# A change to a kernel

A Trainium2 kernel in raw Bass. Each change is traced through the code before it is run; then its result is given, and at the end why.

## The inputs

The reference program's inputs, by name, type and shape:

~~~text
x: float32 [16, 112, 112, 96]
L0_conv_qkv_w: float32 [96, 288]
L0_conv_qkv_b: float32 [288]
L0_conv_proj_w: float32 [96, 96]
L0_conv_proj_b: float32 [96]
L0_conv_rel_bias: float32 [169, 3]
L0_conv_ln1_g: float32 [96]
L0_conv_ln1_b: float32 [96]
L0_conv_ln2_g: float32 [96]
L0_conv_ln2_b: float32 [96]
L0_conv_fc1_w: float32 [96, 384]
L0_conv_fc1_b: float32 [384]
L0_conv_fc2_w: float32 [384, 96]
L0_conv_fc2_b: float32 [96]
L1_conv_dw_kernel: float32 [3, 3, 1, 96]
L1_conv_dw_bias: float32 [96]
L1_conv_pw_kernel: float32 [1, 1, 96, 96]
L1_conv_pw_bias: float32 [96]
L1_conv_gamma: float32 [96]
L1_conv_beta: float32 [96]
L1_conv_moving_mean: float32 [96]
L1_conv_moving_var: float32 [96]
~~~

## The kernel

This version passes the check below. Parts that the changes do not touch are left out, as marked.

~~~python
from contextlib import ExitStack
import numpy as np
import concourse.bass as bass
from concourse import mybir
ALU = mybir.AluOpType
ACT = mybir.ActivationFunctionType
F32 = mybir.dt.float32
AX_X = mybir.AxisListType.X
WS, SHIFT = 7, 3
NT = WS * WS
HW, C, HEADS = 112, 96, 3
HD = C // HEADS
NWIN = HW // WS
TOK = WS * HW
PT_ = WS * NWIN
HALF = TOK // 2
HID = 4 * C
MC = HID // 128
PAIRS = NWIN // 2
GROUPS = [(0, 3), (3, 3), (6, 2)]
HEAD_ORDER = ((0, 1, 2), (2, 0, 1))
HALVES = ((0, 4), (4, 3))
SCALE = float(HD) ** -0.5
LN_EPS, BN_EPS = 1e-4, 1e-3
MASKED = -100.0
MAP_W = HW + 2
AREA = 10
AREAS = 5
TOP_ROWS, LOW_ROWS = 5, 2
LOOP_FIRST = 5
UNROLL = 4
def swin_conv_kernel(nc, x, qkv_w, qkv_b, proj_w, proj_b, rel_bias_rt, ln1_g, ln1_b, ln2_g, ln2_b,
                     fc1_w, fc1_b, fc2_w, fc2_b, dw_kernel, dw_bias, pw_kernel, pw_bias, gamma, beta,
                     moving_mean, moving_var, eye, rolled_eye, mask, head_blocks, out):
    B = x.shape[0]
    NS = B * NWIN
    LOOPS = (NS - 2 - LOOP_FIRST) // UNROLL
    x_chunks = x.rearrange("b h (c j) f -> (b h c) (j f)", j=WS)
    out_rows = out.rearrange("b h w f -> (b h) w f")
    def nth(strip, tiles, tile):
        if isinstance(strip, int) and strip > NS - 1:
            return tiles * NS
        return tiles * strip + tile + 1
    def wait(eng, sem, count):
        if isinstance(count, int) and count <= 0:
            return
        eng.wait_ge(sem, count)
    def has(strip):
        return not isinstance(strip, int) or 0 <= strip < NS
    def start(value, most):
        if isinstance(value, int):
            return value
        return nc.s_assert_within(value, 0, most,
                                  skip_runtime_bounds_check_because="it follows from the strip's number")
    def steps(eng, step, first=-2):
        for t in range(first, LOOP_FIRST):
            step(t, t % UNROLL)
        with eng.Fori(0, LOOPS) as it:
            for u in range(UNROLL):
                step(it * UNROLL + (LOOP_FIRST + u), (LOOP_FIRST + u) % UNROLL)
        for t in range(LOOP_FIRST + UNROLL * LOOPS, NS + 3):
            step(t, t % UNROLL)
    def is_zero(value, period):
        return 1 - (value + period - 1) // period
    def area_of_strip(s):
        k = s % NWIN
        own = k % 2 + (k + 1) // NWIN + is_zero(s % (2 * NWIN), 2 * NWIN) * 3 \
            + is_zero((s + NWIN) % (2 * NWIN), 2 * NWIN) * 4
        return own * AREA
# ... lines 70 to 74 left out
    with ExitStack() as ctx:
        def sb(name, *shape):
            return ctx.enter_context(nc.sbuf_tensor(name, list(shape), F32))
        def sem(name):
            return ctx.enter_context(nc.semaphore(name))
# ... lines 80 to 90 left out
        bqkv = sb("bqkv", C, 3)
        bfc1 = sb("bfc1", 128, MC)
        minus_half = sb("minus_half", 128, WS)
        x_in = sb("x_in", PT_, 4, WS, C)
        xn = sb("xn", PT_, WS, C)
        x1 = sb("x1", PT_, WS, C)
        x1n = sb("x1n", PT_, WS, C)
        o_tile = sb("o_tile", HW, 2, WS, C)
        xT = sb("xT", C, NWIN, 2, 64)
        qT = sb("qT", C, TOK + 16)
        kbd = sb("kbd", C, HEADS + 1, TOK)
        prob = sb("prob", 128, PAIRS * HEADS, 64)
        vbd = sb("vbd", 128, 2, NWIN * C + HD)
        probT = sb("probT", 128, 4, 3, 128)
# ... lines 105 to 109 left out
        smax = sb("smax", 128, PAIRS * HEADS)
        ssum = sb("ssum", 128, PAIRS * HEADS)
        srec = sb("srec", 128, PAIRS * HEADS)
        ln = [{name: sb(f"{name}{i}", PT_, *shape) for name, shape in
               (("stats", (WS, 6)), ("sum", (WS,)), ("diff", (WS,)), ("dev", (WS,)), ("between", (WS,)),
                ("within", (WS,)), ("minus_mean", (WS,)), ("var_eps", (WS,)), ("rstd", (WS,)))} for i in (1, 2)]
        bank = [ctx.enter_context(nc.psum_tensor(f"bank{i}", [128, 512], F32)) for i in range(8)]
        const_loaded, rows_loaded = sem("const_loaded"), sem("rows_loaded")
        bias_loaded, bias_doubled, row_moved = sem("bias_loaded"), sem("bias_doubled"), sem("row_moved")
        pool_cleared, dve_set, pe_set, pool_set = sem("pool_cleared"), sem("dve_set"), sem("pe_set"), sem("pool_set")
        x_loaded = [sem(f"x_loaded{i}") for i in range(4)]
        out_stored = [sem(f"out_stored{i}") for i in range(2)]
        xt_psum, q_psum, k_psum, v_psum = sem("xt_psum"), sem("q_psum"), sem("k_psum"), sem("v_psum")
        s_psum, pt_psum, o_psum, proj_psum = sem("s_psum"), sem("pt_psum"), sem("o_psum"), sem("proj_psum")
        x1t_psum, h_psum, y_psum, yt_psum = sem("x1t_psum"), sem("h_psum"), sem("y_psum"), sem("yt_psum")
        pw_psum = sem("pw_psum")
        xt_ready, q_ready, k_ready, exp_done = sem("xt_ready"), sem("q_ready"), sem("k_ready"), sem("exp_done")
        pt_ready, o_ready, x1t_ready = sem("pt_ready"), sem("o_ready"), sem("x1t_ready")
        h_ready, ymap_ready = sem("h_ready"), sem("ymap_ready")
        s_biased, max_ready, sum_done, rec_ready = sem("s_biased"), sem("max_ready"), sem("sum_done"), sem("rec_ready")
        v_ready, y_ready, x1_ready, out_ready = sem("v_ready"), sem("y_ready"), sem("x1_ready"), sem("out_ready")
        stats_done = [sem("stats1_done"), sem("stats2_done")]
        parts_done = [sem("parts1_done"), sem("parts2_done")]
        halves_done = [sem("halves1_done"), sem("halves2_done")]
        ln_ready = [sem("ln1_ready"), sem("ln2_ready")]
        top_done, low_done = sem("top_done"), sem("low_done")
        shifted, p_ready = sem("shifted"), sem("p_ready")
        rstd_done = [sem("rstd1_done"), sem("rstd2_done")]
        xn_ready, x1n_ready = sem("xn_ready"), sem("x1n_ready")
        bias0 = hT[:, 0, 0:HEADS * NT]
        maskt = hT[:, 1, 0:4 * NT].rearrange("p (a b m) -> p a b m", a=2, b=2)
        pw_raw = hT[0:C, 2, 0:C]
# ... lines 142 to 148 left out
        inv_row, var_eps, row_a, row_b, pw_row, std_row, mh_row = (scratch[:, i * C:(i + 1) * C] for i in range(7))
        block = ctx.enter_context(nc.Block())
        @block.sync
        def _(sp):
# ... lines 153 to 167 left out
            def load(t, phase):
                s = t + 3
                if not has(s):
                    return
                slot = (phase + 3) % UNROLL
                wait(sp, x1_ready, nth(t - 1, 2, 1))
                image, k = s // NWIN, s % NWIN
                first = (image * HW + k * WS + SHIFT) * NWIN
                wrapped = (image * HW + (k + 1) % NWIN * WS) * NWIN
                top = (WS - SHIFT) * NWIN
                dst = x_in[:, slot].rearrange("p j f -> p (j f)")
                sp.dma_start(dst[0:top], x_chunks[bass.ds(start(first, B * HW * NWIN - top), top)]).then_inc(x_loaded[slot], 16)
                sp.dma_start(dst[top:PT_], x_chunks[bass.ds(start(wrapped, B * HW * NWIN - (PT_ - top)), PT_ - top)]).then_inc(x_loaded[slot], 16)
            def store(t, phase):
                i = t - 3
                if not has(i):
                    return
                slot = phase % 2
                wait(sp, out_ready, nth(i, 2, 1))
                image, k = i // NWIN, (i + 1) % NWIN
                top = image * HW + k * WS + 2
                low = image * HW + (k + 1) % NWIN * WS
                for row, at, n in ((top, 0, TOP_ROWS), (low, TOP_ROWS, LOW_ROWS)):
                    sp.dma_start(out_rows[bass.ds(start(row, B * HW - n), n)].rearrange("r w f -> w r f"),
                                 o_tile[:, slot, at:at + n]).then_inc(out_stored[slot], 16)
            def step(t, phase):
                load(t, phase)
                store(t, phase)
            sp.wait_ge(pool_cleared, 1)
            side = 2 * WS - 1
            for jx in range(WS):
                for ry in range(WS):
                    n = jx * WS + ry
                    src = rel_bias_rt[:, WS - 1 - jx:side - jx, WS - 1 - ry:side - ry]
                    sp.dma_start(bias0[n:n + 1], src).then_inc(bias_loaded, 16)
            load(-3, 1)
            load(-2, 2)
            sp.wait_ge(bias_loaded, 16 * NT)
            sp.dma_start(bias0[64:64 + NT], bias0[0:NT]).then_inc(bias_doubled, 16)
            sp.wait_ge(dve_set, 6)
            sp.dma_start(wproj[C:C + 1], proj_row).then_inc(row_moved, 16)
            sp.wait_ge(dve_set, 12)
            sp.dma_start(wpw[C:C + 1], pw_row).then_inc(row_moved, 16)
            steps(sp, step, first=-1)
            stores = [(NS + 1) // 2, NS // 2]
            sp.wait_ge(out_stored[1], 32 * stores[0])
            sp.wait_ge(out_stored[0], 32 * stores[1])
        @block.tensor
        def _(pe):
# ... lines 217 to 228 left out
            pe.wait_ge(row_moved, 32)
            pe.wait_ge(pool_cleared, 2)
            def scores(t):
                if not has(t):
                    return
                wait(pe, q_ready, nth(t, 2, 1))
                wait(pe, k_ready, nth(t, 2, 1))
                for g, (first, n) in enumerate(GROUPS):
                    if g == 0:
                        wait(pe, xt_ready, nth(t + 1, 2, 1))
                    elif g == 1:
                        wait(pe, out_ready, nth(t - 4, 2, 0))
                    else:
                        wait(pe, ymap_ready, nth(t - 2, 2, 1))
                    for p in range(n):
                        for side in range(2):
                            w = 2 * (first + p) + side
                            mm = pe.matmul(bank[g][64 * side:64 * side + 64, p * HEADS * NT:(p + 1) * HEADS * NT],
                                           qT[:, w * NT:w * NT + 64],
                                           kbd[:, 1 - (first + p) % 2:4 - (first + p) % 2, w * NT:(w + 1) * NT],
                                           start=True, stop=True)
                    mm.then_inc(s_psum, 1)
            def queries_keys(t):
                if not has(t + 1):
                    return
                wait(pe, xt_ready, nth(t + 1, 2, 1))
                for u in range(2):
                    if u == 0:
                        wait(pe, out_ready, nth(t - 4, 2, 1))
                    else:
                        wait(pe, ymap_ready, nth(t - 2, 2, 0))
                    pe.matmul(bank[3 + u][0:C, 0:HALF], wqkv[:, 0:C], xT[:, 8 * u:8 * u + 8, 0, 0:NT],
                              start=True, stop=True).then_inc(q_psum, 1)
                for u in range(2):
                    if u == 0:
                        wait(pe, x1_ready, nth(t - 1, 2, 0))
                    else:
                        wait(pe, o_ready, nth(t - 1, 2, 1))
                    pe.matmul(bank[5 + u][0:C, 0:HALF], wqkv[:, C:2 * C], xT[:, 8 * u:8 * u + 8, 0, 0:NT],
                              start=True, stop=True).then_inc(k_psum, 1)
            def values(t, tiles):
                if not has(t + 1):
                    return
                for i in tiles:
                    if i < 2:
                        wait(pe, s_biased, nth(t, 3, i + 1))
                    else:
                        wait(pe, q_ready, nth(t + 1, 2, i - 2))
                    for j in range(4):
                        w = 4 * i + j
                        mm = pe.matmul(bank[1 + i][:, j * C:(j + 1) * C], xT[:, w], wqkv[:, 2 * C:3 * C],
                                       start=True, stop=True)
                    mm.then_inc(v_psum, 1)
            def turn_x1(t):
                if not has(t - 1):
                    return
                wait(pe, x1n_ready, nth(t - 1, 1, 0))
                for i, (js, b) in enumerate(((range(0, 4), 7), (range(4, 7), 0))):
                    if i == 0:
                        wait(pe, x1_ready, nth(t - 1, 2, 1))
                    else:
                        wait(pe, s_biased, nth(t, 3, 0))
                    for a, j in enumerate(js):
                        mm = pe.transpose(bank[b][0:C, a * PT_:(a + 1) * PT_], x1n[:, j, :], ident[0:PT_, 0:PT_])
                    mm.then_inc(x1t_psum, 1)
            def mlp(t):
                if not has(t - 1):
                    return
                for i in range(2 * MC):
                    half, m = i // MC, i % MC
                    first, n = ((0, 4), (4, 3))[half]
                    if m == 0:
                        wait(pe, x1t_ready, nth(t - 1, 2, half))
                    if i < 2:
                        wait(pe, k_ready, nth(t + 1, 2, i))
                    elif i == 2:
                        wait(pe, x1t_ready, nth(t - 1, 2, 0))
                    else:
                        wait(pe, h_ready, nth(t - 1, 6, i - 3))
                    pe.matmul(bank[5 + i % 3][:, 0:n * PT_], w1[:, m * 128:(m + 1) * 128],
                              x1T[:, first * PT_:(first + n) * PT_], start=True, stop=True).then_inc(h_psum, 1)
                for half, (first, n) in enumerate(((0, 4), (4, 3))):
                    wait(pe, h_ready, nth(t - 1, 6, 3 * half + 2))
                    if half == 0:
                        wait(pe, x1t_ready, nth(t - 1, 2, 1))
                    else:
                        wait(pe, v_ready, nth(t + 1, 4, 0))
                    for a in range(n):
                        j = first + a
                        for m in range(MC):
                            mm = pe.matmul(bank[half][0:PT_, a * C:(a + 1) * C], hT[:, m, j * PT_:(j + 1) * PT_],
                                           w2[:, m, :], start=(m == 0), stop=(m == MC - 1))
                    mm.then_inc(y_psum, 1)
# ... lines 322 to 349 left out
            def attend(t, phase):
                if not has(t):
                    return
                turn_probs(t, 0)
                turn_probs(t, 1)
                turn_probs(t, 2)
                weigh_values(t, phase, 0)
                turn_probs(t, 3)
                for d in range(1, 4):
                    weigh_values(t, phase, d)
            def turn_x(t):
                if not has(t + 2):
                    return
                wait(pe, xn_ready, nth(t + 2, 1, 0))
                for i, (js, perm, b) in enumerate(((range(3, 7), ident[0:PT_, 0:PT_], 7),
                                                   (range(0, 3), roll[:], 0))):
                    if i == 0:
                        wait(pe, h_ready, nth(t - 1, 6, 5))
                    else:
                        wait(pe, y_ready, nth(t - 1, 2, 0))
                    for a, j in enumerate(js):
                        mm = pe.transpose(bank[b][0:C, a * PT_:(a + 1) * PT_], xn[:, j, :], perm)
                    mm.then_inc(xt_psum, 1)
            def pointwise(t):
                if not has(t - 3):
                    return
                wait(pe, top_done, nth(t - 3, 9, 8))
                wait(pe, low_done, nth(t - 3, 9, 8))
                for i, (first, n, b) in enumerate(((0, 4, 1), (4, 3, 3))):
                    if i == 0:
                        wait(pe, y_ready, nth(t - 1, 2, 1))
                    else:
                        wait(pe, pt_ready, nth(t, 4, 1))
                    for a in range(n):
                        mm = pe.matmul(bank[b][0:HW, a * C:(a + 1) * C], acc[:, first + a, :], wpw[:],
                                       start=True, stop=True)
                    mm.then_inc(pw_psum, 1)
            def turn_y(t):
                if not has(t - 1):
                    return
                for i, (first, n, b) in enumerate(((0, 4, 4), (4, 3, 2))):
                    wait(pe, y_ready, nth(t - 1, 2, i))
                    wait(pe, pt_ready, nth(t, 4, i + 2))
                    for a in range(n):
                        mm = pe.transpose(bank[b][0:C, a * PT_:(a + 1) * PT_], x1[:, first + a, :],
                                          ident[0:PT_, 0:PT_])
                    mm.then_inc(yt_psum, 1)
            def project(t):
                if not has(t):
                    return
                wait(pe, o_ready, nth(t, 2, 1))
                for i, (first, n, b) in enumerate(((0, 4, 5), (4, 3, 7))):
                    if i == 1:
                        wait(pe, xt_ready, nth(t + 2, 2, 0))
                    for a in range(n):
                        j = first + a
                        col = j - SHIFT if j >= SHIFT else j - SHIFT + WS
                        mm = pe.matmul(bank[b][0:PT_, a * C:(a + 1) * C],
                                       attnT[:, col * WS:(col + 1) * WS, :], wproj[:],
                                       start=True, stop=True)
                    mm.then_inc(proj_psum, 1)
            def step(t, phase):
                scores(t)
                queries_keys(t)
                values(t, range(0, 3))
                turn_x1(t)
                values(t, range(3, 4))
                mlp(t)
                attend(t, phase)
                turn_x(t)
                pointwise(t)
                turn_y(t)
                project(t)
            steps(pe, step)
        @block.scalar
        def _(act):
            act.wait_ge(dve_set, 14)
            act.wait_ge(pool_cleared, 2)
            def exps(t):
                if not has(t):
                    return
                for g, (first, n) in enumerate(GROUPS):
                    wait(act, shifted, nth(t, 3, g))
                    p = prob[:, HEADS * first:HEADS * (first + n), 0:NT]
                    act.activation(p, p, ACT.Exp).then_inc(exp_done, 1)
            def queries_keys(t):
                if not has(t + 1):
                    return
                wait(act, s_psum, nth(t, 3, 2))
                for u in range(2):
                    wait(act, q_psum, nth(t + 1, 2, u))
                    act.activation(qT[:, u * HALF:(u + 1) * HALF], bank[3 + u][0:C, 0:HALF], ACT.Identity,
                                   bias=bqkv[:, 0:1], scale=SCALE).then_inc(q_ready, 1)
                for u in range(2):
                    wait(act, k_psum, nth(t + 1, 2, u))
                    for h in range(HEADS):
                        hp = slice(h * HD, (h + 1) * HD)
                        dst = kbd[hp, h + 1, u * HALF:(u + 1) * HALF]
                        src = bank[5 + u][hp, 0:HALF]
                        if h == HEADS - 1:
                            dst = kbd[hp, 0:4:3, u * HALF:(u + 1) * HALF]
                            src = src.unsqueeze(1).broadcast_to([HD, 2, HALF])
                        last = act.activation(dst, src, ACT.Identity, bias=bqkv[hp, 1:2])
                    last.then_inc(k_ready, 1)
            def x1_turned(t):
                if not has(t - 1):
                    return
                wait(act, h_psum, nth(t - 2, 6, 5))
                for i, (first, n, b) in enumerate(((0, 4, 7), (4, 3, 0))):
                    wait(act, x1t_psum, nth(t - 1, 2, i))
                    act.copy(x1T[:, first * PT_:(first + n) * PT_], bank[b][0:C, 0:n * PT_]).then_inc(x1t_ready, 1)
            def gelus(t):
                if not has(t - 1):
                    return
                wait(act, y_psum, nth(t - 2, 2, 1))
                for i in range(2 * MC):
                    half, m = i // MC, i % MC
                    first, n = ((0, 4), (4, 3))[half]
                    wait(act, h_psum, nth(t - 1, 6, i))
                    act.activation(hT[:, m, first * PT_:(first + n) * PT_], bank[5 + i % 3][:, 0:n * PT_],
                                   ACT.Gelu_apprx_tanh, bias=bfc1[:, m:m + 1]).then_inc(h_ready, 1)
            def probs_turned(t):
                if not has(t):
                    return
                wait(act, o_psum, nth(t - 1, 2, 1))
                for d in range(4):
                    wait(act, pt_psum, nth(t, 4, d))
                    act.copy(probT[:, d].rearrange("p i n -> p (i n)"), bank[(2, 3, 4, 2)[d]][:, 0:384])\
                        .then_inc(pt_ready, 1)
            def attention_out(t):
                if not has(t):
                    return
                wait(act, proj_psum, nth(t - 1, 2, 1))
                far = (WS - SHIFT) * WS
                for u in range(2):
                    wait(act, o_psum, nth(t, 2, u))
                    src = bank[5 + u][0:C, 0:8 * NT].rearrange("p (w n) -> p w n", w=8)
                    dst = attnT[0:C].rearrange("p n w -> p w n")
                    act.copy(dst[:, 8 * u:8 * u + 8, 0:far], src[:, :, 0:far])
                    inner = 8 - u
                    last = act.copy(dst[:, 8 * u + 1:8 * u + 1 + inner, far:], src[:, 0:inner, far:])
                    if u == 1:
                        last = act.copy(dst[:, 0, far:], src[:, 7, far:])
                    last.then_inc(o_ready, 1)
            def x_turned(t):
                if not has(t + 2):
                    return
                wait(act, v_psum, nth(t + 1, 4, 3))
                for i, (first, n, b) in enumerate(((0, 4, 7), (4, 3, 0))):
                    wait(act, xt_psum, nth(t + 2, 2, i))
                    src = bank[b][0:C, 0:n * PT_].rearrange("p (n w) -> p n w", w=NWIN)
                    src = src.unsqueeze(1).broadcast_to([C, 2, n * WS, NWIN])
                    dst = xT[:].rearrange("p w d n -> p d n w")[:, :, first * WS:(first + n) * WS, :]
                    act.copy(dst, src).then_inc(xt_ready, 1)
            def into_map(t, phase):
# ... lines 505 to 515 left out
                for i, ((first, n), b) in enumerate(zip(HALVES, (4, 2))):
                    wait(act, yt_psum, nth(s, 2, i))
                    src = bank[b][0:C, 0:n * PT_].rearrange("p (j r c) -> p j r c", j=n, r=WS)
                    for r0, nr, row in parts:
                        dst = ymap[:, bass.ds(start(row, AREAS * AREA - nr), nr), 1:1 + HW].rearrange("p r (c j) -> p j r c", j=WS)
                        last = act.activation(dst[:, first:first + n], src[:, :, r0:r0 + nr, :], ACT.Relu,
                                              bias=cols[:, 4:5])
                    last.then_inc(ymap_ready, 1)
            def step(t, phase):
                exps(t)
                queries_keys(t)
                x1_turned(t)
                gelus(t)
                probs_turned(t)
                attention_out(t)
                x_turned(t)
                into_map(t, phase)
            steps(act, step)
        @block.vector
        def _(dve):
# ... lines 536 to 572 left out
            def add_bias(t, phase, g):
                if not has(t):
                    return
                first, n = GROUPS[g]
                if g == 0:
                    wait(dve, pt_psum, nth(t - 1, 4, 3))
                wait(dve, s_psum, nth(t, 3, g))
                which = (t % NWIN + 1) // NWIN if phase == UNROLL - 1 else 0
                bias = (table[:, which] if isinstance(which, int) else table[:, bass.ds(start(which, 1), 1)].squeeze(1))
                dst = prob[:, HEADS * first:HEADS * (first + n), 0:NT]
                dve.tensor_tensor(dst,
                                  bank[g][:, 0:n * HEADS * NT].rearrange("p (a m) -> p a m", m=NT),
                                  bias[:, HEADS * first:HEADS * (first + n)],
                                  ALU.add).then_inc(s_biased, 1)
                wait(dve, s_biased, nth(t, 3, g))
                dve.tensor_reduce(smax[:, HEADS * first:HEADS * (first + n)], dst, AX_X, ALU.max)\
                    .then_inc(max_ready, 1)
            def add_up(t, g):
                if not has(t):
                    return
                first, n = GROUPS[g]
                at = slice(HEADS * first, HEADS * (first + n))
                wait(dve, exp_done, nth(t, 3, g))
                p = prob[:, HEADS * first:HEADS * (first + n), 0:NT]
                dve.tensor_reduce(ssum[:, at], p, AX_X, ALU.add).then_inc(sum_done, 1)
                wait(dve, sum_done, nth(t, 3, g))
                dve.reciprocal(srec[:, at], ssum[:, at]).then_inc(rec_ready, 1)
            def tap(t, i):
                c = t - 3
                if not has(c):
                    return
                dy, dx = i // 3 - 1, i % 3
                top = area_below_strip(c) + 1 + dy
                low = top + TOP_ROWS + ((c + 1) % NWIN + 1) // NWIN
                if i == 0:
                    wait(dve, ymap_ready, nth(c + 1, 2, 1))
                    wait(dve, pw_psum, nth(t - 4, 2, 1))
                for row, at, n, done in ((top, 0, TOP_ROWS, top_done), (low, TOP_ROWS, LOW_ROWS, low_done)):
                    src = ymap[:, bass.ds(start(row, AREAS * AREA - n), n), dx:dx + HW]
                    dst = acc[0:C, at:at + n, :]
                    if i == 0:
                        dve.tensor_scalar(dst, src, taps[:, 0:1], None, ALU.mult).then_inc(done, 1)
                    else:
                        wait(dve, done, nth(c, 9, i - 1))
                        dve.scalar_tensor_tensor(out=dst, in0=src, scalar=taps[:, i:i + 1], in1=dst,
                                                 op0=ALU.mult, op1=ALU.add).then_inc(done, 1)
            def values(t, phase, i):
                if not has(t + 1):
                    return
                wait(dve, o_psum, nth(t - 1, 2, 1))
                wait(dve, v_psum, nth(t + 1, 4, i))
                dst = vbd[:, (phase + 1) % 2, 4 * i * C:4 * (i + 1) * C].rearrange("p (w f) -> p w f", w=4)
                dve.tensor_tensor(dst, bank[1 + i][:, 0:4 * C].rearrange("p (w f) -> p w f", w=4), heads[:],
                                  ALU.mult).then_inc(v_ready, 1)
# ... lines 627 to 637 left out
                dve.tensor_scalar(b["minus_mean"][:], b["sum"][:], -0.5, None, ALU.mult)
                dve.scalar_tensor_tensor(out=b["between"][:], in0=b["diff"][:], scalar=0.25, in1=b["diff"][:],
                                         op0=ALU.mult, op1=ALU.mult)
                dve.tensor_scalar(b["within"][:], b["dev"][:], 1.0 / C, eps, ALU.mult, ALU.add)\
                    .then_inc(halves_done[which], 1)
                wait(dve, halves_done[which], nth(s, 1, 0))
                dve.tensor_tensor(b["var_eps"][:], b["between"][:], b["within"][:], ALU.add)\
                    .then_inc(ln_ready[which], 1)
            def norm_x(t, phase):
                if not has(t + 2):
                    return
                slot = (phase + 2) % UNROLL
                wait(dve, xn_ready, nth(t + 1, 1, 0))
                wait(dve, x_loaded[slot], 32 * ((t + 2) // UNROLL + 1))
                norm_stats(0, t + 2, x_in[:, slot], LN_EPS)
            def add_x1(t):
                if not has(t - 1):
                    return
                wait(dve, x1n_ready, nth(t - 1, 1, 0))
                wait(dve, x1_ready, nth(t - 1, 2, 1))
                for i, (first, n) in enumerate(((0, 4), (4, 3))):
                    wait(dve, y_psum, nth(t - 1, 2, i))
                    js = slice(first, first + n)
                    dve.tensor_tensor(x1[:, js], bank[i][0:PT_, 0:n * C].rearrange("p (j f) -> p j f", j=n),
                                      x1[:, js], ALU.add).then_inc(y_ready, 1)
            def outputs(t, phase):
                if not has(t - 3):
                    return
                slot = phase % 2
                wait(dve, out_stored[slot], 32 * ((t - 3) // 2))
                for i, (first, n, b) in enumerate(((0, 4, 1), (4, 3, 3))):
                    wait(dve, pw_psum, nth(t - 3, 2, i))
                    dve.tensor_copy(o_tile[:, slot, first:first + n],
                                    bank[b][0:HW, 0:n * C].rearrange("p (r f) -> p r f", r=n))\
                        .then_inc(out_ready, 1)
            def add_x(t, phase):
                if not has(t):
                    return
                wait(dve, yt_psum, nth(t - 1, 2, 1))
                for i, (first, n, b) in enumerate(((0, 4, 5), (4, 3, 7))):
                    wait(dve, proj_psum, nth(t, 2, i))
                    js = slice(first, first + n)
                    dve.tensor_tensor(x1[:, js], bank[b][0:PT_, 0:n * C].rearrange("p (j f) -> p j f", j=n),
                                      x_in[:, phase, js], ALU.add).then_inc(x1_ready, 1)
                wait(dve, x1_ready, nth(t, 2, 1))
                norm_stats(1, t, x1, LN_EPS)
            def step(t, phase):
                for g in range(3):
                    add_bias(t, phase, g)
                    tap(t, g)
                for g in range(3):
                    add_up(t, g)
                    if g < 2:
                        tap(t, 3 + g)
                for i in range(4):
                    values(t, phase, i)
                    tap(t, 5 + i)
                norm_x(t, phase)
                add_x1(t)
                outputs(t, phase)
                add_x(t, phase)
            steps(dve, step)
        @block.gpsimd
        def _(pool):
            pool.memset(bias0, 0.0).then_inc(pool_cleared, 1)
            pool.memset(mh_row, -0.5)
            pool.memset(minus_half[:], -0.5)
            pool.memset(kbd[:], 0.0)
            pool.memset(prob[:], 0.0)
            pool.memset(vbd[:, :, NWIN * C:], 0.0)
            pool.memset(xT[:], 0.0)
            pool.memset(qT[:, TOK:], 0.0)
            pool.memset(ymap[:], 0.0).then_inc(pool_cleared, 1)
            pool.wait_ge(pool_cleared, 2)
            pool.wait_ge(dve_set, 8)
            pool.tensor_tensor(std_row, var_eps, mh_row, ALU.pow).then_inc(pool_set, 1)
            def shift(t, g):
                if not has(t):
                    return
                first, n = GROUPS[g]
                wait(pool, max_ready, nth(t, 3, g))
                p = prob[:, HEADS * first:HEADS * (first + n), 0:NT]
                m = smax[:, HEADS * first:HEADS * (first + n)].unsqueeze(2).broadcast_to([128, HEADS * n, NT])
                pool.tensor_tensor(p, p, m, ALU.subtract).then_inc(shifted, 1)
            def divide(t, g):
                if not has(t):
                    return
                first, n = GROUPS[g]
                wait(pool, rec_ready, nth(t, 3, g))
                p = prob[:, HEADS * first:HEADS * (first + n), 0:NT]
                r = srec[:, HEADS * first:HEADS * (first + n)].unsqueeze(2).broadcast_to([128, HEADS * n, NT])
                pool.tensor_tensor(p, p, r, ALU.mult).then_inc(p_ready, 1)
            def root(which, s):
                b = ln[which]
                wait(pool, ln_ready[which], nth(s, 1, 0))
                pool.tensor_tensor(b["rstd"][:], b["var_eps"][:], minus_half[0:PT_], ALU.pow)\
                    .then_inc(rstd_done[which], 1)
            def apply(which, dst, src, ready):
                b = ln[which]
                for j in range(WS):
                    last = pool.tensor_scalar(dst[:, j], src[:, j], b["minus_mean"][:, j:j + 1],
                                              b["rstd"][:, j:j + 1], ALU.add, ALU.mult)
                last.then_inc(ready, 1)
            def step(t, phase):
                shift(t, 0)
                shift(t, 1)
                if has(t - 1):
                    root(1, t - 1)
                    wait(pool, x1t_psum, nth(t - 2, 2, 1))
                    wait(pool, rstd_done[1], nth(t - 1, 1, 0))
                shift(t, 2)
                if has(t - 1):
                    apply(1, x1n, x1, x1n_ready)
                divide(t, 0)
                divide(t, 1)
                if has(t + 2):
                    root(0, t + 2)
                    wait(pool, xt_psum, nth(t + 1, 2, 1))
                    wait(pool, rstd_done[0], nth(t + 2, 1, 0))
                divide(t, 2)
                if has(t + 2):
                    apply(0, xn, x_in[:, (phase + 2) % UNROLL], xn_ready)
            steps(pool, step)
_F = "float32"
_BLOCK = "L0_conv_"
_CONV = "L1_conv_"
_INS = ([_BLOCK + n for n in ("qkv_w", "qkv_b", "proj_w", "proj_b", "rel_bias", "ln1_g", "ln1_b", "ln2_g", "ln2_b",
# ... lines 765 to 790 left out
def kernel(**inputs):
# ... lines 792 to 795 left out
    def give(name, a):
        a = np.ascontiguousarray(a)
        arrays[name] = a
        args.append(nc.dram_tensor(name, a.shape, mybir.dt.from_np(a.dtype), kind="ExternalInput").ap())
# ... lines 800 to 815 left out
    args.append(nc.dram_tensor("out_0", shape, F32, kind="ExternalOutput").ap())
# ... lines 817 to 820 left out
~~~

## The check

Each version is built for the chip and then run in the instruction-level simulator with its race detector on. The run must end, and the outputs must be finite and agree with the reference within bounds. A version can fail by a data race, a semaphore race, a deadlock, NaN or inf, wrong values, a read of memory that it has not written, or a refusal by the build. The simulator fills memory that was never written with NaN and refuses most reads of bytes that still belong to an earlier tile.

## Change 1, to the kernel above

~~~diff
--- before.py
+++ after.py
@@ -27,14 +27,15 @@
 AREA = 10
 AREAS = 5
 TOP_ROWS, LOW_ROWS = 5, 2
-LOOP_FIRST = 5
+LOOP_FIRST = 6
+KEYS = 4 * 16
 UNROLL = 4
 def swin_conv_kernel(nc, x, qkv_w, qkv_b, proj_w, proj_b, rel_bias_rt, ln1_g, ln1_b, ln2_g, ln2_b,
                      fc1_w, fc1_b, fc2_w, fc2_b, dw_kernel, dw_bias, pw_kernel, pw_bias, gamma, beta,
                      moving_mean, moving_var, eye, rolled_eye, mask, head_blocks, out):
     B = x.shape[0]
     NS = B * NWIN
-    LOOPS = (NS - 2 - LOOP_FIRST) // UNROLL
+    LOOPS = (NS - 3 - LOOP_FIRST) // UNROLL
     x_chunks = x.rearrange("b h (c j) f -> (b h c) (j f)", j=WS)
     out_rows = out.rearrange("b h w f -> (b h) w f")
     def nth(strip, tiles, tile):
@@ -58,7 +59,7 @@
         with eng.Fori(0, LOOPS) as it:
             for u in range(UNROLL):
                 step(it * UNROLL + (LOOP_FIRST + u), (LOOP_FIRST + u) % UNROLL)
-        for t in range(LOOP_FIRST + UNROLL * LOOPS, NS + 3):
+        for t in range(LOOP_FIRST + UNROLL * LOOPS, NS + 4):
             step(t, t % UNROLL)
     def is_zero(value, period):
         return 1 - (value + period - 1) // period
@@ -98,6 +99,7 @@
         o_tile = sb("o_tile", HW, 2, WS, C)
         xT = sb("xT", C, NWIN, 2, 64)
         qT = sb("qT", C, TOK + 16)
+        kT = sb("kT", C, TOK)
         kbd = sb("kbd", C, HEADS + 1, TOK)
         prob = sb("prob", 128, PAIRS * HEADS, 64)
         vbd = sb("vbd", 128, 2, NWIN * C + HD)
@@ -112,22 +114,25 @@
         srec = sb("srec", 128, PAIRS * HEADS)
         ln = [{name: sb(f"{name}{i}", PT_, *shape) for name, shape in
                (("stats", (WS, 6)), ("sum", (WS,)), ("diff", (WS,)), ("dev", (WS,)), ("between", (WS,)),
-                ("within", (WS,)), ("minus_mean", (WS,)), ("var_eps", (WS,)), ("rstd", (WS,)))} for i in (1, 2)]
+                ("within", (WS,)), ("minus_mean", (WS,)), ("var_eps", (WS,)), ("rstd", (WS,)),
+                ("offset", (WS,)))} for i in (1, 2)]
         bank = [ctx.enter_context(nc.psum_tensor(f"bank{i}", [128, 512], F32)) for i in range(8)]
         const_loaded, rows_loaded = sem("const_loaded"), sem("rows_loaded")
         bias_loaded, bias_doubled, row_moved = sem("bias_loaded"), sem("bias_doubled"), sem("row_moved")
         pool_cleared, dve_set, pe_set, pool_set = sem("pool_cleared"), sem("dve_set"), sem("pe_set"), sem("pool_set")
         x_loaded = [sem(f"x_loaded{i}") for i in range(4)]
         out_stored = [sem(f"out_stored{i}") for i in range(2)]
+        k_ready = sem("k_ready")
         xt_psum, q_psum, k_psum, v_psum = sem("xt_psum"), sem("q_psum"), sem("k_psum"), sem("v_psum")
         s_psum, pt_psum, o_psum, proj_psum = sem("s_psum"), sem("pt_psum"), sem("o_psum"), sem("proj_psum")
         x1t_psum, h_psum, y_psum, yt_psum = sem("x1t_psum"), sem("h_psum"), sem("y_psum"), sem("yt_psum")
         pw_psum = sem("pw_psum")
-        xt_ready, q_ready, k_ready, exp_done = sem("xt_ready"), sem("q_ready"), sem("k_ready"), sem("exp_done")
+        xt_ready, q_ready, k_copied, exp_done = sem("xt_ready"), sem("q_ready"), sem("k_copied"), sem("exp_done")
         pt_ready, o_ready, x1t_ready = sem("pt_ready"), sem("o_ready"), sem("x1t_ready")
-        h_ready, ymap_ready = sem("h_ready"), sem("ymap_ready")
+        h_ready, ymap_ready, out_ready = sem("h_ready"), sem("ymap_ready"), sem("out_ready")
+        xn_ready, x1n_ready = sem("xn_ready"), sem("x1n_ready")
         s_biased, max_ready, sum_done, rec_ready = sem("s_biased"), sem("max_ready"), sem("sum_done"), sem("rec_ready")
-        v_ready, y_ready, x1_ready, out_ready = sem("v_ready"), sem("y_ready"), sem("x1_ready"), sem("out_ready")
+        v_ready, y_ready, x1_ready = sem("v_ready"), sem("y_ready"), sem("x1_ready")
         stats_done = [sem("stats1_done"), sem("stats2_done")]
         parts_done = [sem("parts1_done"), sem("parts2_done")]
         halves_done = [sem("halves1_done"), sem("halves2_done")]
@@ -135,7 +140,7 @@
         top_done, low_done = sem("top_done"), sem("low_done")
         shifted, p_ready = sem("shifted"), sem("p_ready")
         rstd_done = [sem("rstd1_done"), sem("rstd2_done")]
-        xn_ready, x1n_ready = sem("xn_ready"), sem("x1n_ready")
+        scale_ready = [sem("scale1_ready"), sem("scale2_ready")]
         bias0 = hT[:, 0, 0:HEADS * NT]
         maskt = hT[:, 1, 0:4 * NT].rearrange("p (a b m) -> p a b m", a=2, b=2)
         pw_raw = hT[0:C, 2, 0:C]
@@ -178,8 +183,16 @@
                 dst = x_in[:, slot].rearrange("p j f -> p (j f)")
                 sp.dma_start(dst[0:top], x_chunks[bass.ds(start(first, B * HW * NWIN - top), top)]).then_inc(x_loaded[slot], 16)
                 sp.dma_start(dst[top:PT_], x_chunks[bass.ds(start(wrapped, B * HW * NWIN - (PT_ - top)), PT_ - top)]).then_inc(x_loaded[slot], 16)
+            def spread_keys(t):
+                if not has(t + 1):
+                    return
+                wait(sp, s_psum, nth(t, 3, 2))
+                wait(sp, k_copied, nth(t + 1, 2, 1))
+                for h, part in ((0, 1), (1, 2), (2, 0), (2, 3)):
+                    hp = slice(h * HD, (h + 1) * HD)
+                    sp.dma_start(kbd[hp, part, :], kT[hp, :]).then_inc(k_ready, 16)
             def store(t, phase):
-                i = t - 3
+                i = t - 4
                 if not has(i):
                     return
                 slot = phase % 2
@@ -192,6 +205,7 @@
                                  o_tile[:, slot, at:at + n]).then_inc(out_stored[slot], 16)
             def step(t, phase):
                 load(t, phase)
+                spread_keys(t)
                 store(t, phase)
             sp.wait_ge(pool_cleared, 1)
             side = 2 * WS - 1
@@ -201,14 +215,14 @@
                     src = rel_bias_rt[:, WS - 1 - jx:side - jx, WS - 1 - ry:side - ry]
                     sp.dma_start(bias0[n:n + 1], src).then_inc(bias_loaded, 16)
             load(-3, 1)
-            load(-2, 2)
             sp.wait_ge(bias_loaded, 16 * NT)
             sp.dma_start(bias0[64:64 + NT], bias0[0:NT]).then_inc(bias_doubled, 16)
             sp.wait_ge(dve_set, 6)
             sp.dma_start(wproj[C:C + 1], proj_row).then_inc(row_moved, 16)
             sp.wait_ge(dve_set, 12)
             sp.dma_start(wpw[C:C + 1], pw_row).then_inc(row_moved, 16)
-            steps(sp, step, first=-1)
+            sp.wait_ge(pool_cleared, 2)
+            steps(sp, step)
             stores = [(NS + 1) // 2, NS // 2]
             sp.wait_ge(out_stored[1], 32 * stores[0])
             sp.wait_ge(out_stored[0], 32 * stores[1])
@@ -232,12 +246,12 @@
                 if not has(t):
                     return
                 wait(pe, q_ready, nth(t, 2, 1))
-                wait(pe, k_ready, nth(t, 2, 1))
+                wait(pe, k_ready, KEYS * nth(t, 1, 0))
                 for g, (first, n) in enumerate(GROUPS):
                     if g == 0:
                         wait(pe, xt_ready, nth(t + 1, 2, 1))
                     elif g == 1:
-                        wait(pe, out_ready, nth(t - 4, 2, 0))
+                        wait(pe, y_ready, nth(t - 2, 2, 1))
                     else:
                         wait(pe, ymap_ready, nth(t - 2, 2, 1))
                     for p in range(n):
@@ -254,7 +268,7 @@
                 wait(pe, xt_ready, nth(t + 1, 2, 1))
                 for u in range(2):
                     if u == 0:
-                        wait(pe, out_ready, nth(t - 4, 2, 1))
+                        wait(pe, pt_ready, nth(t - 1, 4, 1))
                     else:
                         wait(pe, ymap_ready, nth(t - 2, 2, 0))
                     pe.matmul(bank[3 + u][0:C, 0:HALF], wqkv[:, 0:C], xT[:, 8 * u:8 * u + 8, 0, 0:NT],
@@ -266,10 +280,10 @@
                         wait(pe, o_ready, nth(t - 1, 2, 1))
                     pe.matmul(bank[5 + u][0:C, 0:HALF], wqkv[:, C:2 * C], xT[:, 8 * u:8 * u + 8, 0, 0:NT],
                               start=True, stop=True).then_inc(k_psum, 1)
-            def values(t, tiles):
+            def values(t):
                 if not has(t + 1):
                     return
-                for i in tiles:
+                for i in range(4):
                     if i < 2:
                         wait(pe, s_biased, nth(t, 3, i + 1))
                     else:
@@ -286,8 +300,10 @@
                 for i, (js, b) in enumerate(((range(0, 4), 7), (range(4, 7), 0))):
                     if i == 0:
                         wait(pe, x1_ready, nth(t - 1, 2, 1))
+                        wait(pe, out_ready, nth(t - 4, 2, 0))
                     else:
                         wait(pe, s_biased, nth(t, 3, 0))
+                        wait(pe, out_ready, nth(t - 4, 2, 1))
                     for a, j in enumerate(js):
                         mm = pe.transpose(bank[b][0:C, a * PT_:(a + 1) * PT_], x1n[:, j, :], ident[0:PT_, 0:PT_])
                     mm.then_inc(x1t_psum, 1)
@@ -300,7 +316,7 @@
                     if m == 0:
                         wait(pe, x1t_ready, nth(t - 1, 2, half))
                     if i < 2:
-                        wait(pe, k_ready, nth(t + 1, 2, i))
+                        wait(pe, k_copied, nth(t + 1, 2, i))
                     elif i == 2:
                         wait(pe, x1t_ready, nth(t - 1, 2, 0))
                     else:
@@ -371,15 +387,16 @@
                         mm = pe.transpose(bank[b][0:C, a * PT_:(a + 1) * PT_], xn[:, j, :], perm)
                     mm.then_inc(xt_psum, 1)
             def pointwise(t):
-                if not has(t - 3):
-                    return
-                wait(pe, top_done, nth(t - 3, 9, 8))
-                wait(pe, low_done, nth(t - 3, 9, 8))
-                for i, (first, n, b) in enumerate(((0, 4, 1), (4, 3, 3))):
+                if not has(t - 4):
+                    return
+                wait(pe, top_done, nth(t - 4, 9, 8))
+                wait(pe, low_done, nth(t - 4, 9, 8))
+                for i, ((first, n), b) in enumerate(zip(HALVES, (7, 0))):
                     if i == 0:
-                        wait(pe, y_ready, nth(t - 1, 2, 1))
-                    else:
-                        wait(pe, pt_ready, nth(t, 4, 1))
+                        wait(pe, x1_ready, nth(t - 1, 2, 1))
+                    else:
+                        wait(pe, s_biased, nth(t, 3, 0))
+                    wait(pe, out_ready, nth(t - 5, 2, i))
                     for a in range(n):
                         mm = pe.matmul(bank[b][0:HW, a * C:(a + 1) * C], acc[:, first + a, :], wpw[:],
                                        start=True, stop=True)
@@ -411,13 +428,12 @@
             def step(t, phase):
                 scores(t)
                 queries_keys(t)
-                values(t, range(0, 3))
+                pointwise(t)
+                values(t)
                 turn_x1(t)
-                values(t, range(3, 4))
                 mlp(t)
                 attend(t, phase)
                 turn_x(t)
-                pointwise(t)
                 turn_y(t)
                 project(t)
             steps(pe, step)
@@ -425,13 +441,13 @@
         def _(act):
             act.wait_ge(dve_set, 14)
             act.wait_ge(pool_cleared, 2)
-            def exps(t):
-                if not has(t):
-                    return
-                for g, (first, n) in enumerate(GROUPS):
-                    wait(act, shifted, nth(t, 3, g))
-                    p = prob[:, HEADS * first:HEADS * (first + n), 0:NT]
-                    act.activation(p, p, ACT.Exp).then_inc(exp_done, 1)
+            def exps(t, g):
+                if not has(t):
+                    return
+                first, n = GROUPS[g]
+                wait(act, shifted, nth(t, 3, g))
+                p = prob[:, HEADS * first:HEADS * (first + n), 0:NT]
+                act.activation(p, p, ACT.Exp).then_inc(exp_done, 1)
             def queries_keys(t):
                 if not has(t + 1):
                     return
@@ -440,17 +456,27 @@
                     wait(act, q_psum, nth(t + 1, 2, u))
                     act.activation(qT[:, u * HALF:(u + 1) * HALF], bank[3 + u][0:C, 0:HALF], ACT.Identity,
                                    bias=bqkv[:, 0:1], scale=SCALE).then_inc(q_ready, 1)
+                wait(act, k_ready, KEYS * nth(t, 1, 0))
                 for u in range(2):
                     wait(act, k_psum, nth(t + 1, 2, u))
-                    for h in range(HEADS):
-                        hp = slice(h * HD, (h + 1) * HD)
-                        dst = kbd[hp, h + 1, u * HALF:(u + 1) * HALF]
-                        src = bank[5 + u][hp, 0:HALF]
-                        if h == HEADS - 1:
-                            dst = kbd[hp, 0:4:3, u * HALF:(u + 1) * HALF]
-                            src = src.unsqueeze(1).broadcast_to([HD, 2, HALF])
-                        last = act.activation(dst, src, ACT.Identity, bias=bqkv[hp, 1:2])
-                    last.then_inc(k_ready, 1)
+                    act.activation(kT[:, u * HALF:(u + 1) * HALF], bank[5 + u][0:C, 0:HALF], ACT.Identity,
+                                   bias=bqkv[:, 1:2]).then_inc(k_copied, 1)
+            def outputs(t, phase):
+                if not has(t - 4):
+                    return
+                slot = phase % 2
+                wait(act, out_stored[slot], 32 * ((t - 4) // 2))
+                for i, ((first, n), b) in enumerate(zip(HALVES, (7, 0))):
+                    wait(act, pw_psum, nth(t - 4, 2, i))
+                    act.copy(o_tile[:, slot, first:first + n],
+                             bank[b][0:HW, 0:n * C].rearrange("p (r f) -> p r f", r=n)).then_inc(out_ready, 1)
+            def normalise(which, s, dst, src, ready):
+                b = ln[which]
+                wait(act, scale_ready[which], nth(s, 1, 0))
+                for j in range(WS):
+                    last = act.activation(dst[:, j], src[:, j], ACT.Identity, bias=b["offset"][:, j:j + 1],
+                                          scale=b["rstd"][:, j:j + 1])
+                last.then_inc(ready, 1)
             def x1_turned(t):
                 if not has(t - 1):
                     return
@@ -522,10 +548,19 @@
                                               bias=cols[:, 4:5])
                     last.then_inc(ymap_ready, 1)
             def step(t, phase):
-                exps(t)
                 queries_keys(t)
+                outputs(t, phase)
+                if has(t - 1):
+                    wait(act, x1t_psum, nth(t - 2, 2, 1))
+                    normalise(1, t - 1, x1n, x1, x1n_ready)
+                exps(t, 0)
+                exps(t, 1)
                 x1_turned(t)
+                exps(t, 2)
                 gelus(t)
+                if has(t + 2):
+                    wait(act, xt_psum, nth(t + 1, 2, 1))
+                    normalise(0, t + 2, xn, x_in[:, (phase + 2) % UNROLL], xn_ready)
                 probs_turned(t)
                 attention_out(t)
                 x_turned(t)
@@ -584,9 +619,13 @@
                                   bank[g][:, 0:n * HEADS * NT].rearrange("p (a m) -> p a m", m=NT),
                                   bias[:, HEADS * first:HEADS * (first + n)],
                                   ALU.add).then_inc(s_biased, 1)
+            def find_max(t, g):
+                if not has(t):
+                    return
+                first, n = GROUPS[g]
+                at = slice(HEADS * first, HEADS * (first + n))
                 wait(dve, s_biased, nth(t, 3, g))
-                dve.tensor_reduce(smax[:, HEADS * first:HEADS * (first + n)], dst, AX_X, ALU.max)\
-                    .then_inc(max_ready, 1)
+                dve.tensor_reduce(smax[:, at], prob[:, at, 0:NT], AX_X, ALU.max).then_inc(max_ready, 1)
             def add_up(t, g):
                 if not has(t):
                     return
@@ -660,16 +699,6 @@
                     js = slice(first, first + n)
                     dve.tensor_tensor(x1[:, js], bank[i][0:PT_, 0:n * C].rearrange("p (j f) -> p j f", j=n),
                                       x1[:, js], ALU.add).then_inc(y_ready, 1)
-            def outputs(t, phase):
-                if not has(t - 3):
-                    return
-                slot = phase % 2
-                wait(dve, out_stored[slot], 32 * ((t - 3) // 2))
-                for i, (first, n, b) in enumerate(((0, 4, 1), (4, 3, 3))):
-                    wait(dve, pw_psum, nth(t - 3, 2, i))
-                    dve.tensor_copy(o_tile[:, slot, first:first + n],
-                                    bank[b][0:HW, 0:n * C].rearrange("p (r f) -> p r f", r=n))\
-                        .then_inc(out_ready, 1)
             def add_x(t, phase):
                 if not has(t):
                     return
@@ -684,17 +713,23 @@
             def step(t, phase):
                 for g in range(3):
                     add_bias(t, phase, g)
-                    tap(t, g)
                 for g in range(3):
-                    add_up(t, g)
-                    if g < 2:
-                        tap(t, 3 + g)
-                for i in range(4):
-                    values(t, phase, i)
-                    tap(t, 5 + i)
+                    find_max(t, g)
+                tap(t, 0)
+                tap(t, 1)
+                values(t, phase, 0)
+                values(t, phase, 1)
+                add_up(t, 0)
+                add_up(t, 1)
+                values(t, phase, 2)
+                values(t, phase, 3)
+                add_up(t, 2)
                 norm_x(t, phase)
+                tap(t, 2)
+                tap(t, 3)
                 add_x1(t)
-                outputs(t, phase)
+                for i in range(4, 9):
+                    tap(t, i)
                 add_x(t, phase)
             steps(dve, step)
         @block.gpsimd
@@ -732,31 +767,19 @@
                 wait(pool, ln_ready[which], nth(s, 1, 0))
                 pool.tensor_tensor(b["rstd"][:], b["var_eps"][:], minus_half[0:PT_], ALU.pow)\
                     .then_inc(rstd_done[which], 1)
-            def apply(which, dst, src, ready):
-                b = ln[which]
-                for j in range(WS):
-                    last = pool.tensor_scalar(dst[:, j], src[:, j], b["minus_mean"][:, j:j + 1],
-                                              b["rstd"][:, j:j + 1], ALU.add, ALU.mult)
-                last.then_inc(ready, 1)
+                wait(pool, rstd_done[which], nth(s, 1, 0))
+                pool.tensor_tensor(b["offset"][:], b["minus_mean"][:], b["rstd"][:], ALU.mult)\
+                    .then_inc(scale_ready[which], 1)
             def step(t, phase):
+                if has(t - 1):
+                    root(1, t - 1)
                 shift(t, 0)
                 shift(t, 1)
-                if has(t - 1):
-                    root(1, t - 1)
-                    wait(pool, x1t_psum, nth(t - 2, 2, 1))
-                    wait(pool, rstd_done[1], nth(t - 1, 1, 0))
                 shift(t, 2)
-                if has(t - 1):
-                    apply(1, x1n, x1, x1n_ready)
-                divide(t, 0)
-                divide(t, 1)
+                for g in range(3):
+                    divide(t, g)
                 if has(t + 2):
                     root(0, t + 2)
-                    wait(pool, xt_psum, nth(t + 1, 2, 1))
-                    wait(pool, rstd_done[0], nth(t + 2, 1, 0))
-                divide(t, 2)
-                if has(t + 2):
-                    apply(0, xn, x_in[:, (phase + 2) % UNROLL], xn_ready)
             steps(pool, step)
 _F = "float32"
 _BLOCK = "L0_conv_"
~~~

### Trace

1. Hunks in order.
   - Constants: `LOOP_FIRST` 6, `KEYS` 64, `LOOPS`, tail to `NS + 4`.
   - New SBUF `kT` and `offset`; semaphores `k_copied`, `scale_ready`; `k_ready` now counts DMAs.
   - SP: `spread_keys` (kT to kbd); `store` at t-4; `load(-2,2)` moves into `steps`.
   - PE: new waits for banks 1 and 3; `pointwise` moves to banks 7 and 0, strip t-4, after `queries_keys`; `turn_x1` waits on `out_ready`; `mlp` waits on `k_copied`.
   - ACT: k copy, `outputs`, `normalise`, new order.
   - DVE: `find_max` split off, taps moved, `outputs` removed.
   - Pool: `apply` removed, `offset` product added.

2. Loop bounds. Are all strips in the loop valid? The first t is 6, so t-5 is 1. The last is at most 6 + (NS-9) - 1 = NS-4, so `load` reaches strip NS-1. Phase (6+u)%4 equals t%4. The tail ends at t = NS+3, whose t-4 is NS-1. Closed.

3. Loads. `load(-3,1)` fills strip 0, slot 0. `steps` starts at -2 with phase 2: strip 1, slot 1. t=-1: strip 2, slot 2. Step t overwrites the slot of strip t-1 after `x1_ready` nth(t-1,2,1). The new ACT reader of that slot ran at step t-3, and its `xn_ready` precedes turn_x, the projection and that `x1_ready`. Closed.

4. Keys. The old writes were head 0 to part 1, head 1 to part 2, head 2 to parts 3 and 0; the DMA list gives the same. At t=-1 `k_copied` must be 2, and four DMAs bring `k_ready` to 64; `scores(0)` waits 64. At t=0 SP waits `s_psum` 3 before overwriting kbd, and `k_copied` 4. ACT waits `k_ready` 64 before rewriting kT, so the old DMA reads have landed. Can DMAs of two strips mix on `k_ready`? `s_psum` of t exists only after PE met 64*(t+1), so a batch is complete before the next. The Trainium skill warns against partial counts from DMAs sharing a semaphore; only whole batches are waited for. The kbd zero fill is covered by SP's `wait_ge(pool_cleared, 2)`.

5. Bank 7 and bank 0 in `pointwise(t)`. Bank 7 was last written by `project(t-1)` and read by `add_x`: `x1_ready` nth(t-1,2,1) closes it. Bank 0 was written by `scores(t)` g=0, read by DVE: `s_biased` nth(t,3,0). At t=NS no scores run, and bank 0 last held y of strip NS-2. Does anything order the DVE read? `turn_y(NS-1)` on PE waited `y_ready` of NS-2, both halves. At NS+1, `turn_y(NS)` does so for NS-1. At NS+2 and NS+3, `out_ready` nth(t-5,2,i) protects it. Then `turn_x1` waits `out_ready` t-4 for both banks. The skill's same-bank collision rule is met.

6. Banks 1 and 3. With pointwise gone, bank 1 is last y half 1 of strip t-2: `y_ready` nth(t-2,2,1). Bank 3 is last the turned probabilities d=1, whose bank ACT reads: `pt_ready` nth(t-1,4,1). Bank 5 and 6 hidden tiles wait `k_copied` 2(t+1)+1 and +2, matching the k reads. Closed.

7. acc and output tile. `tap(t,0)` for strip t-3 waits `pw_psum` nth(t-4,2,1), exactly the pointwise of step t; that pointwise waits `top_done` and `low_done` of t-4, finished at DVE step t-1. `o_tile` slot t%2: at t=6 (strip 2) ACT waits 32, strip 0's two DMAs. Even strips now sit in slot 0 while the final waits keep the old halves; NS = 16B is even, so both are 32*NS/2.

8. Layer norm. Offset is minus_mean*rstd, and ACT gives rstd*x + offset, the same value. Pool waits `rstd_done` before reading rstd; ACT waits `scale_ready`. DVE rewrites ln[0] only after `xn_ready` t+1, and ln[1] after `add_x1` has waited `x1n_ready` t-1. xn waits `xt_psum` t+1, x1n waits `x1t_psum` t-2. Scale and bias are [112,1] columns, which the skill allows on ScalarE. x1 is updated after `x1n_ready`.

9. Softmax. `find_max` waits `s_biased` 3t+g+1; pool's shift waits `max_ready`; prob is rewritten only after `pt_psum` t-1, d=3. smax and srec readers precede that count. Closed.

10. Cycle search in a middle step. ACT's first blocks (k copy, outputs, normalise 1) need PE scores, queries, pointwise and ln results of step t-1. PE pointwise needs `s_biased` g=0, `x1_ready` and `top_done` of earlier DVE work. DVE taps 0 and 1 need pointwise; values need PE values, which need only s_biased and q_ready. exps 2 follows `x1_turned`, which needs turn_x1, already fed. ACT normalise 0 needs pool root 0, behind divides, behind `add_up` 2, behind exps 2, earlier on ACT. `probs_turned` follows. `add_x1` needs y_psum; mlp needs gelus, ahead of normalise 0. SP's `spread_keys(t)` waits for ACT's step t and its load only for DVE's step t-1. No cycle.

11. ymap. Strips of equal parity share an area, so `into_map(t)` for strip t-1 may overwrite rows that taps of t-3 read. Taps 4 to 8 now follow `add_x1`, so `yt_psum` no longer implies them, nor does pointwise, now at t-4. Is there an explicit wait on `top_done` and `low_done`? It would be in the left-out lines of `into_map`, so this remains unseen. No printed line shows a fault, and such a wait would cause no cycle, because taps 4 to 8 need nothing from that ACT block.

12. Space and engines. kT adds 3136 bytes per partition and offset 56; the printed large tiles sum to well below 208 KiB. GpSimd touches no PSUM, and DMA goes SBUF to SBUF at partitions 0, 32 and 64. Legal.

13. Weighing. The riskiest visible access is the DMA rewrite of kbd, closed by `wait(sp, s_psum, nth(t, 3, 2))`, with kT closed by the `k_ready` wait on ACT. The only open point is the unseen ymap guard, which would give a data race if it were absent. The forecast is a pass.

Verdict before the run: it passes the check (chance of passing: 77 in 100).

### Result

The version passed the check.

## Why change 1 passed

A near version read memory that it had not written, or went out of bounds:

~~~text
OOBError: RegAP byte_offset=77199360 out of bounds for memref in_x with byte size max_offset=77070336
~~~

From that version to this one:

~~~diff
--- before.py
+++ after.py
@@ -36,5 +36,5 @@
     B = x.shape[0]
     NS = B * NWIN
-    LOOPS = (NS - 2 - LOOP_FIRST) // UNROLL
+    LOOPS = (NS - 3 - LOOP_FIRST) // UNROLL
     x_chunks = x.rearrange("b h (c j) f -> (b h c) (j f)", j=WS)
     out_rows = out.rearrange("b h w f -> (b h) w f")
@@ -397,4 +397,5 @@
                     else:
                         wait(pe, s_biased, nth(t, 3, 0))
+                    wait(pe, out_ready, nth(t - 5, 2, i))
                     for a in range(n):
                         mm = pe.matmul(bank[b][0:HW, a * C:(a + 1) * C], acc[:, first + a, :], wpw[:],
~~~

The rule comes from the code: inside `Fori` the strip is an expression, so `has` returns true and `start` skips the runtime bounds check. The last looped `t` must keep `load`'s `t + 3` at or below NS - 1.

The message's 77070336 bytes are 16 images of 112 × 112 × 96 fp32 values, so NS is 256. In the near version `LOOPS` is (256 - 2 - 6) // 4 = 62 and the last looped `t` is 253. `load` then asks for strip 256: row 16 × 112 + 3 = 1795, times 43008 bytes, is 77199360, exactly the reported offset.

`(NS - 3 - LOOP_FIRST) // UNROLL` gives 61. The last looped `t` is 249, and the tail from 250 uses integers, where `has` refuses strip 256. The earlier kernel was protected by `LOOP_FIRST = 5`: 62 trips ended at 252, which loads strip 255.

The near version also lacked `wait(pe, out_ready, nth(t - 5, 2, i))`. From t = NS + 2 no `turn_x1` ran in the preceding step to order ACT's read of banks 7 and 0 before the next pointwise write. That wait does so. Its absence alone was not run, and the message says nothing of it.

On a chip. No chip run of this version is shown, and a pass in the simulator leaves that open.

The trace in hindsight. The forecast was right. Step 2 decided the bound: at most NS - 4 = 252, with 249 the actual last looped trip for NS = 256. Step 5 found the tail's `out_ready` guard on banks 7 and 0. One sentence of step 11 is too broad: by `area_of_strip`, strips of equal parity do not all share an area. The last strip of an image takes area 2, and the first takes area 3 or 4. The sentence holds for the other strips, so the question that step 11 raises stands. Recounted: `KEYS` batches of 64, `k_copied` 2 then 4, 3136 bytes for `kT`, 56 for `offset`, and 128 strips per output slot. Step 11 rested on left-out lines of `into_map` and `area_below_strip`. The pass settles in the simulator that no race on `ymap` was reported there; the guarding line stays unseen. Step 2 left NS symbolic and did not test the old `NS - 2` with the new `LOOP_FIRST`.

To carry over. When a software pipeline's loop start or depth changes, compute the last looped trip with real sizes and check its furthest-ahead load, since range guards do not act on runtime indices. Then check each PSUM reuse in the tail, where stages that carried waits no longer run.
